# A change to a kernel

A Trainium2 kernel in raw Bass. Each change is traced through the code before it is run; then its result is given, and at the end why.

## The inputs

From the reference program:

~~~python
kernel_name = 'mk_gnn_resnorm_d2_gnn_r32_f093d8'
~~~

The reference program's inputs, by name, type and shape:

~~~text
x: float32 [50000, 128]
src: int32 [75000]
dst: int32 [75000]
L0_gnn_Wl0: float32 [128, 128]
L0_gnn_Wr0: float32 [128, 128]
L0_gnn_att0: float32 [128]
L0_gnn_b0: float32 [128]
L0_gnn_Wl1: float32 [128, 128]
L0_gnn_Wr1: float32 [128, 128]
L0_gnn_att1: float32 [128]
L0_gnn_b1: float32 [128]
L0_gnn_Wl2: float32 [128, 128]
L0_gnn_Wr2: float32 [128, 128]
L0_gnn_att2: float32 [128]
L0_gnn_b2: float32 [128]
L1_gnn_W1: float32 [128, 128]
L1_gnn_b1: float32 [128]
L1_gnn_WA: float32 [128, 128]
L1_gnn_WB: float32 [4, 128]
L1_gnn_W2: float32 [128, 256]
L1_gnn_b2: float32 [128]
~~~

## The kernel

This version passes the check below. Parts that the changes do not touch are left out, as marked.

~~~python
import concourse.bass as bass
from concourse import mybir
from contextlib import ExitStack
F32 = mybir.dt.float32
I32 = mybir.dt.int32
ALU = mybir.AluOpType
ACT = mybir.ActivationFunctionType
AX = mybir.AxisListType
P = 128
D = 128
N = 50000
E = 75000
MIX = 4
K = 8
COLS = -(-E // (P * 2 * K)) * 2 * K
CHUNKS = COLS // K
# ... lines 17 to 23 left out
TAIL = N - P * NJ
BIG = 1.0e30
SKIP = 65536.0
PAIRS = COLS // 2
KP = K // 2
# ... lines 29 to 32 left out
SLOPE = 0.2
class Chain:
    def __init__(self, eng, sem):
        self.eng, self.sem, self.n = eng, sem, 0
    def link(self, ins):
        self.n += 1
        ins.then_inc(self.sem, 1)
        self.eng.wait_ge(self.sem, self.n)
    def mark(self, ins):
        self.n += 1
        ins.then_inc(self.sem, 1)
        return self.n
    def after(self, n):
        if n is not None:
            self.eng.wait_ge(self.sem, n)
    def settle(self):
        self.eng.wait_ge(self.sem, self.n)
    def restart(self):
        self.eng.sem_inc(self.sem, 1)
# ... lines 52 to 54 left out
def run_bodies(eng, count, body):
    body(0, first=True, last=False)
    with eng.Fori(1, count - 1, 1) as i:
        body(i, first=False, last=False)
    body(count - 1, first=False, last=True)
def build(nc, t, out):
    ctx = ExitStack()
    with ctx:
        def sb(name, shape, dt=F32):
            return ctx.enter_context(nc.sbuf_tensor(name, shape, dt))
        def sem(name):
            return ctx.enter_context(nc.semaphore(name))
# ... lines 67 to 81 left out
        wbt = sb("wbt", [P, MIX])
        w2t = sb("w2t", [P, 2, D])
        b1_col = sb("b1_col", [P, 1])
        edge_dst = sb("edge_dst", [P, COLS + 2])
# ... lines 86 to 93 stand in the diff
        head = sb("head", [P, COLS])
        count = sb("count", [P, COLS + 1])
        inv_count = sb("inv_count", [P, COLS])
        first_node = sb("first_node", [P, 1], I32)
        own_row = sb("own_row", [P, 1], I32)
        fix_idx = sb("fix_idx", [P, 1], I32)
# ... lines 100 to 102 left out
        run_sum = sb("run_sum", [P, COLS + 1])
        wide = sb("wide", [P, COLS])
        with ExitStack() as scope:
            edge_in = scope.enter_context(nc.sbuf_tensor("edge_in", [P, COLS + 2], I32))
            src_in = scope.enter_context(nc.sbuf_tensor("src_in", [P, COLS], I32))
# ... lines 108 to 112 left out
            both, only, dst_diff, pair_dst = (scope.enter_context(nc.sbuf_tensor(name, [P, PAIRS], F32))
                                              for name in ("both", "only", "dst_diff", "pair_dst"))
# ... lines 115 to 129 left out
            with nc.Block() as block:
# ... lines 131 to 152 left out
                def _(act):
                    with nc.allow_non_contiguous_dma(reason="biases, a word for each partition"):
                        for l in range(3):
                            act.dma_start(wlr[:, l, 0:D], t[f"L0_gnn_Wl{l}"]).then_inc(weights_in, 16)
                            act.dma_start(wlr[:, l, D:2 * D], t[f"L0_gnn_Wr{l}"]).then_inc(weights_in, 16)
                            act.dma_start(att[:, l, :], t[f"L0_gnn_att{l}"].unsqueeze(0).broadcast_to([P, D])).then_inc(weights_in, 16)
                            act.dma_start(gat_bias[:, l:l + 1], t[f"L0_gnn_b{l}"].unsqueeze(1)).then_inc(weights_in, 16)
                        act.dma_start(b1_col[:, :], t["L1_gnn_b1"].unsqueeze(1)).then_inc(weights_in, 16)
                    act.dma_start(b2_rows[:, :], t["L0_gnn_b2"].unsqueeze(0).broadcast_to([P, D])).then_inc(weights_in, 16)
                    act.dma_start(ob_rows[:, :], t["L1_gnn_b2"].unsqueeze(0).broadcast_to([P, D])).then_inc(weights_in, 16)
# ... lines 163 to 187 left out
                def _(dve):
                    chain = Chain(dve, setup_chain)
                    dve.memset(edge_in[:, :], N).then_inc(padded, 1)
                    dve.memset(src_in[:, :], 0).then_inc(padded, 1)
# ... lines 192 to 203 stand in the diff
                    chain.link(dve.tensor_tensor(wide[:, :], here, after, ALU.is_equal))
                    chain.link(dve.scalar_tensor_tensor(scatter_idx[:, :], wide[:, :], SKIP, here, ALU.mult, ALU.add))
                    chain.link(dve.tensor_copy(first_dst[:, :], edge_dst[:, 1:2]))
                    chain.link(dve.tensor_scalar(wide[:, :], wide[:, :], -1.0, 1.0, ALU.mult, ALU.add))
                    chain.link(dve.scalar_tensor_tensor(head[:, :], here, first_dst[:, 0:1], wide[:, :], ALU.is_equal, ALU.mult))
                    chain.link(dve.tensor_reduce(small[:, 0:1], head[:, :], AX.X, ALU.add))
                    chain.link(dve.tensor_scalar(small[:, 1:2], small[:, 0:1], -SKIP, SKIP, ALU.mult, ALU.add))
                    chain.mark(dve.tensor_tensor(fix_idx[:, :], first_dst[:, :], small[:, 1:2], ALU.add))
                    chain.mark(dve.tensor_scalar(first_node[:, :], first_dst[:, :], float(N - 1), None, ALU.min))
                    def pairs(ap):
# ... lines 214 to 224 stand in the diff
                    dve.wait_ge(consts_made, 4)
                    chain.link(dve.tensor_reduce(small[:, 2:3], tri[:, :], AX.X, ALU.add))
                    chain.link(dve.tensor_scalar(small[:, 3:4], small[:, 2:3], 2.0, float(DUMP), ALU.mult, ALU.add))
# ... lines 228 to 233 stand in the diff
                    chain.link(dve.tensor_tensor(only[:, :], head_a, head_b, ALU.add))
                    chain.link(dve.tensor_scalar(both[:, :], both[:, :], -1.0, 1.0, ALU.mult, ALU.add))
                    chain.link(dve.tensor_tensor(only[:, :], only[:, :], both[:, :], ALU.mult))
                    chain.link(dve.tensor_scalar(dst_diff[:, :], pair_dst[:, :], -1.0, small[:, 4:5], ALU.mult, ALU.add))
                    chain.link(dve.tensor_tensor(dst_diff[:, :], dst_diff[:, :], only[:, :], ALU.mult))
                    chain.mark(dve.tensor_tensor(pair_idx[:, :], pair_dst[:, :], dst_diff[:, :], ALU.add))
                    chain.link(dve.tensor_reduce(small[:, 5:6], only[:, :], AX.X, ALU.add))
# ... lines 241 to 245 left out
                    chain.link(dve.tensor_tensor_scan(count[:, 1:COLS + 1], cont[:, :], wide[:, :], 0.0, ALU.mult, ALU.add))
                    chain.mark(dve.reciprocal(inv_count[:, :], count[:, 1:COLS + 1]))
# ... lines 248 to 272 left out
        with ExitStack() as scope:
            mixing_pass(nc, scope, hidden, agg_table,
                        dict(ident=ident, gather_idx=gather_idx, scatter_idx=scatter_idx, cont=cont,
# ... lines 276 to 280 left out
def gather(pool, dst, table, idx):
    return pool.indirect_dma_start(dst, None, table[:, :], bass.IndirectOffsetOnAxis(ap=idx, axis=0))
def scatter(pool, table, idx, rows):
    return pool.indirect_dma_start(table[:, :], bass.IndirectOffsetOnAxis(ap=idx, axis=0), rows, None,
                                   bounds_check=N - 1, oob_is_err=False)
def scatter_block(pool, table, idx, rows):
    return pool.indirect_dma_start(table[:, :], bass.IndirectOffsetOnAxis(ap=idx, axis=0), rows, None)
class GatSignals:
    def __init__(self, sem):
# ... lines 290 to 292 left out
        self.seed_projected = sem("seed_projected")
        self.idx_staged = sem("idx_staged")
        self.gathered = [sem(f"gathered{s}") for s in range(2)]
        self.turned = sem("turned")
# ... lines 297 to 303 stand in the diff
        self.part_ready = sem("part_ready")
        self.outs_ready = sem("outs_ready")
        self.scattered = sem("scattered")
        self.chain = sem("chain")
        self.pool_passed = sem("pool_passed")
        self.dve_passed = sem("dve_passed")
# ... lines 310 to 312 left out
        self.fix_pe = sem("fix_pe")
        self.fix_act = sem("fix_act")
def gat_layer(nc, scope, sg, l, table_in, table_out, w, att_rows, bias, c):
    def sb(name, shape, dt=F32):
        return scope.enter_context(nc.sbuf_tensor(f"g{l}_{name}", shape, dt))
    def ps(name):
        return scope.enter_context(nc.psum_tensor(f"g{l}_{name}", [P, 512], F32))
# ... lines 320 to 326 stand in the diff
    grown = sb("grown", [P, 2 * K])
    inv_sum = sb("inv_sum", [P, K])
    old_share = [sb(f"old_share{s}", [P, K]) for s in range(2)]
# ... lines 330 to 341 stand in the diff
    diag = sb("diag", [P, 2 * P])
    share = sb("share", [P, P + 1])
    share_t = sb("share_t", [P, P])
    fixed = sb("fixed", [P, D])
# ... lines 346 to 350 left out
    BODIES = CHUNKS // 2
    DONE, TURNS = l * CHUNKS, l * BODIES
    STAGED = l * (CHUNKS // 4 * 4 + 4)
    with nc.Block() as block:
        @block.gpsimd
        def _(pool):
            gather(pool, rows[1][:, 0, :], table_in, c["first_node"][:, 0:1]).then_inc(sg.seed_gathered, 16)
            pool.wait_ge(sg.idx_staged, STAGED + 1)
            scatter(pool, table_out, c["fix_idx"][:, 0:1], fixed[:, :]).then_inc(sg.fix_scattered, 16)
            def step(v):
                if v.live(0):
                    n, s, r = v.chunk(0), v.slot(0, 2), v.slot(0, 4)
                    if not isinstance(n, int) or n >= 2:
                        pool.wait_ge(sg.turned, (n + (DONE - 1)) * 2)
                    elif n == 1:
                        pool.wait_ge(sg.seed_turned, l + 1)
                    pool.wait_ge(sg.idx_staged, n + (STAGED + 1))
                    pool.sem_inc(sg.pool_passed, 1)
                if v.live(4):
                    pool.wait_ge(sg.outs_ready, v.chunk(4) + (DONE + 1))
                    pool.sem_inc(sg.pool_passed, 1)
                    if isinstance(v.chunk(4), int) and v.chunk(4) == 0:
                        pool.wait_ge(sg.fix_scattered, 16 * (2 * l + 1))
                for j in range(KP):
                    if v.live(4):
                        n, s = v.chunk(4), v.slot(4, 2)
                        if not (isinstance(n, int) and n == 0 and j == 0):
                            pool.wait_ge(sg.scattered, n * (16 * KP) + (DONE * KP + j) * 16)
                            pool.sem_inc(sg.pool_passed, 1)
                        scatter_block(pool, table_out, sidx[s][:, j:j + 1],
                                      blocks[s][:, j, :, :].rearrange("p a d -> p (a d)")).then_inc(sg.scattered, 16)
                    if v.live(0):
                        s, r = v.slot(0, 2), v.slot(0, 4)
                        for k in (2 * j, 2 * j + 1):
                            gather(pool, rows[s][:, k, :], table_in, gidx[r][:, k:k + 1]).then_inc(sg.gathered[s], 16)
            pipeline(pool, CHUNKS, 4, 4, 4, step)
            pool.wait_ge(sg.scattered, 16 * KP * (DONE + CHUNKS))
        @block.tensor
        def _(pe):
            pe.wait_ge(sg.seed_gathered, 16 * (l + 1))
            pe.transpose(ps_b[0][:, 0:P], rows[1][:, 0, :], c["ident"][:, :]).then_inc(sg.seed_turned, 1)
            pe.wait_ge(sg.seed_evacuated, l + 1)
            pe.matmul(ps_b[0][:, P:2 * P], rows_t[0][:, 0:P], w[:, D:2 * D], start=True, stop=True).then_inc(sg.seed_projected, 1)
            def body(i, first, last):
                for s in range(2):
                    n = i * 2 + s
                    at = n + DONE
                    pe.wait_ge(sg.gathered[s], (i + (TURNS + 1)) * (16 * K))
                    for h in range(2):
                        if not (first and s == 0):
                            pe.wait_ge(sg.evacuated, at * 2 - 1 + h)
                        for k in range(4):
                            ins = pe.transpose(ps_t[h][:, k * P:(k + 1) * P], rows[s][:, 4 * h + k, :], c["ident"][:, :])
                        ins.then_inc(sg.turned, 1)
                    for j in range(4):
                        if j % 2 == 0:
                            pe.wait_ge(sg.evacuated, at * 2 + 1 + j // 2)
                        if not (first and s == 0):
                            pe.wait_ge(sg.xlr_ready, at * 4 - 3 + j)
                        for k in range(2):
                            kk = (2 * j + k) % 4
                            ins = pe.matmul(ps_x[j][:, k * 2 * D:(k + 1) * 2 * D],
                                            rows_t[j // 2][:, kk * P:(kk + 1) * P], w, start=True, stop=True)
                        ins.then_inc(sg.projected, 1)
            run_bodies(pe, BODIES, body)
        @block.scalar
        def _(act):
            act.wait_ge(sg.seed_turned, l + 1)
            activate(act, rows_t[0][:, 0:P], ps_b[0][:, 0:P]).then_inc(sg.seed_evacuated, 1)
            def evacuate(n, s, full):
                for h in range(2):
                    act.wait_ge(sg.turned, (n + DONE) * 2 + 1 + h)
                    if full:
                        act.wait_ge(sg.projected, (n + DONE) * 4 - 2 + 2 * h)
                    elif h == 0:
                        act.wait_ge(sg.seed_projected, l + 1)
                    activate(act, rows_t[h][:, :], ps_t[h][:, :]).then_inc(sg.evacuated, 1)
                for j in range(4):
                    act.wait_ge(sg.projected, (n + DONE) * 4 + 1 + j)
                    act.activation(xlr[s][:, 2 * j:2 * j + 2, :], ps_x[j][:, :].rearrange("p (a b) -> p a b", a=2),
                                   ACT.Copy).then_inc(sg.xlr_ready, 1)
            evacuate(0, 0, False)
            def body(i, first, last):
                for s in range(2):
# ... lines 435 to 442 stand in the diff
                    act.activation(grown[:, :], drop[:, :], ACT.Exp).then_inc(sg.grown_ready, 1)
                    for k in range(K):
                        act.wait_ge(sg.share_ready, at + 1)
                        act.activation(part[:, k, :], xlr[s][:, k, 0:D], ACT.Copy,
                                       scale=new_share[:, k:k + 1]).then_inc(sg.part_ready, 1)
            run_bodies(act, BODIES, body)
        @block.vector
        def _(dve):
# ... lines 451 to 507 stand in the diff
                new_chunk, old_chunk = v.live(0), v.live(1)
# ... lines 509 to 602 stand in the diff
                done.clear()
            pipeline(dve, CHUNKS, 4, 1, 4, step, settle)
            dve.wait_ge(sg.outs_ready, DONE + CHUNKS)
    with nc.Block() as block:
# ... lines 607 to 614 left out
        def _(dve):
            chain = Chain(dve, sg.chain)
            own_max, own_sum, top, own_share, total, inv = (st[:, j:j + 1] for j in range(6))
            last_max, last_sum = c["run_max"][:, COLS:COLS + 1], c["run_sum"][:, COLS:COLS + 1]
            chain.mark(dve.tensor_scalar(diag[:, 0:P], c["ident"][:, :], last_max, None, ALU.mult))
            chain.settle()
# ... lines 621 to 623 left out
            chain.link(dve.tensor_tensor(c["wide"][:, :], c["run_sum"][:, 1:COLS + 1], c["head"][:, :], ALU.mult))
            chain.link(dve.tensor_reduce(own_sum, c["wide"][:, :], AX.X, ALU.add))
            dve.wait_ge(sg.fix_pe, 3 * l + 1)
            chain.link(dve.tensor_tensor(share[:, 0:P], ps_b[1][:, 0:P], c["take_pen"][:, :], ALU.add))
# ... lines 628 to 630 left out
            chain.settle()
            dve.tensor_scalar(share[:, 0:P], share[:, 0:P], top, None, ALU.subtract).then_inc(sg.fix_dve, 1)
            dve.wait_ge(sg.fix_act, l + 1)
            chain.mark(dve.tensor_tensor(share[:, 0:P], share[:, 0:P], ps_b[1][:, P:2 * P], ALU.mult))
# ... lines 635 to 638 left out
            chain.link(dve.reciprocal(inv, total))
            chain.link(dve.tensor_tensor(own_share, own_share, inv, ALU.mult))
            dve.tensor_scalar(share[:, 0:P], share[:, 0:P], inv, None, ALU.mult).then_inc(sg.fix_dve, 1)
            dve.wait_ge(sg.fix_pe, 3 * l + 2)
            dve.tensor_copy(share_t[:, :], ps_b[0][:, 0:P]).then_inc(sg.fix_dve, 1)
            dve.wait_ge(sg.fix_pe, 3 * l + 3)
            dve.wait_ge(sg.fix_gathered, 16 * (l + 1))
            dve.scalar_tensor_tensor(fixed[:, :], fixed[:, :], own_share, ps_b[1][:, 2 * P:3 * P],
# ... lines 647 to 652 left out
        @block.tensor
        def _(pe):
            pe.wait_ge(sg.fix_dve, 5 * l + 1)
            pe.matmul(ps_b[1][:, 0:2 * P], c["ones"][:, :], diag[:, :], start=True, stop=True).then_inc(sg.fix_pe, 1)
# ... lines 657 to 663 stand in the diff
    def chunk(self, lag):
        return self.i * self.unroll + (self.u - lag)
    def slot(self, lag, ring):
        return (self.u - lag) % ring
    def turn(self, lag, ring):
        return self.i * (self.unroll // ring) + (self.u - lag) // ring
    def live(self, lag):
        n = self.chunk(lag)
        return not isinstance(n, int) or 0 <= n < self.total
def pipeline(eng, total, unroll, lags, ring, step, after=None):
    first = -(-(lags + ring) // unroll)
    last = total // unroll
    def group(i, steps):
        for u in range(steps):
            step(Step(i, u, unroll, total))
        if after:
            after()
    for i in range(first):
        group(i, unroll)
    with eng.Fori(first, last, 1) as i:
        group(i, unroll)
    for v in range(last * unroll, total + lags, unroll):
        group(v // unroll, min(unroll, total + lags - v))
def wait(eng, sem, value):
    if not isinstance(value, int) or value > 0:
# ... lines 689 to 693 left out
def node_rows(table, n, store=False):
    if is_tail(n):
        lo = N - TAIL if store else N - P
# ... lines 697 to 700 left out
class RowNorm:
# ... lines 702 to 719 left out
    def squares(self, act, v, lag=0):
# ... lines 721 to 723 left out
        for j in range(k):
            ins = act.activation(self.sq[:, r, j, :], self.rows[r][:, j, :], ACT.Square,
                                 bias=self.neg_mean[r][:, j:j + 1], accum_out=self.sq_sum[r][:, j:j + 1])
        ins.then_inc(self.sq_ready, 1)
# ... lines 728 to 737 left out
    def normalise(self, dve, chain, v):
        n, r, k = v.chunk(2), v.slot(2, self.ring), node_cols(v.chunk(2))
        dve.wait_ge(self.rstd_ready, n + 1)
        for j in range(k):
            ins = dve.tensor_scalar(self.rows[r][:, j, :], self.rows[r][:, j, :], self.neg_mean[r][:, j:j + 1],
# ... lines 743 to 746 left out
        ins.then_inc(self.y_ready, 1)
def node_pass_hidden(nc, scope, x, gat_out, normed, hidden, c):
    def sb(name, shape, dt=F32):
        return scope.enter_context(nc.sbuf_tensor(f"nh_{name}", shape, dt))
    def ps(name):
        return scope.enter_context(nc.psum_tensor(f"nh_{name}", [P, 512], F32))
    def sem(name):
        return scope.enter_context(nc.semaphore(f"nh_{name}"))
    R = 8
# ... lines 756 to 763 left out
    ps_y, ps_h, ps_b = ([ps(f"{name}{s}") for s in range(2)] for name in ("ps_y", "ps_h", "ps_b"))
# ... lines 765 to 776 left out
    chain_sem = sem("chain")
    with nc.Block() as block:
# ... lines 779 to 800 left out
        def _(pool):
            pool.memset(norm.half[:, :], -0.5).then_inc(biased, 1)
            pool.wait_ge(biased, 1)
            def step(v):
                if v.live(0):
                    n, r, k = v.chunk(0), v.slot(0, L), node_cols(v.chunk(0))
                    pool.wait_ge(loaded[r], (v.turn(0, L) + 1) * 32)
# ... lines 808 to 814 left out
        def _(dve):
            chain = Chain(dve, chain_sem)
            def step(v):
                if v.live(0):
                    n, r, q, k = v.chunk(0), v.slot(0, R), v.slot(0, L), node_cols(v.chunk(0))
                    dve.wait_ge(biased, n + 2)
                    wait(dve, stored_y[r], v.turn(0, R) * 16)
# ... lines 822 to 831 left out
        def _(pe):
            def step(v):
                if v.live(3):
# ... lines 835 to 837 left out
                    for j in range(k):
                        ins = pe.transpose(ps_y[s][:, j * P:(j + 1) * P], y[r][:, j, :], c["ident"][:, :])
                    ins.then_inc(turned, 1)
# ... lines 841 to 845 left out
                if v.live(5):
# ... lines 847 to 849 left out
                    for j in range(k):
                        ins = pe.transpose(ps_b[s][:, j * P:(j + 1) * P], h_t[s][:, j * P:(j + 1) * P], c["ident"][:, :])
                    ins.then_inc(back, 1)
            pipeline(pe, total, L, 5, L, step)
        @block.scalar
        def _(act):
            def step(v):
# ... lines 857 to 868 left out
                if v.live(5):
                    n, r, s, k = v.chunk(5), v.slot(5, R), v.slot(5, 2), node_cols(v.chunk(5))
                    act.wait_ge(back, n + 1)
                    wait(act, stored_h[r], v.turn(5, R) * 16)
# ... lines 873 to 875 left out
def mixing_pass(nc, scope, hidden, agg_table, c):
    def sb(name, shape, dt=F32):
        return scope.enter_context(nc.sbuf_tensor(f"mx_{name}", shape, dt))
    def ps(name):
        return scope.enter_context(nc.psum_tensor(f"mx_{name}", [P, 512], F32))
    def sem(name):
        return scope.enter_context(nc.semaphore(f"mx_{name}"))
    R = 4
    K = KM
# ... lines 885 to 887 left out
    gidx = [sb(f"gidx{r}", [P, K], I32) for r in range(R)]
    sidx = [sb(f"sidx{r}", [P, K], I32) for r in range(R)]
# ... lines 890 to 907 left out
    ps_b = ps("ps_b")
    idx_staged = sem("idx_staged")
    gathered = [sem(f"gathered{r}") for r in range(R)]
# ... lines 911 to 921 left out
    mixed = sem("mixed")
    outs_ready = sem("outs_ready")
    scattered = [sem(f"scattered{r}") for r in range(R)]
    chain_sem = sem("chain")
    pool_passed = sem("pool_passed")
    fix_pe, fix_act, fix_dve, fix_scattered = sem("fix_pe"), sem("fix_act"), sem("fix_dve"), sem("fix_scattered")
    def heads(ap):
        return ap.rearrange("p (m d) -> p m d", m=MIX)
    with nc.Block() as block:
        @block.gpsimd
        def _(pool):
            def step(v):
                if v.live(0):
                    n, r = v.chunk(0), v.slot(0, R)
                    wait(pool, prod_ready, (n - (R - 1)) * K)
                    pool.wait_ge(idx_staged, n + 1)
                    pool.sem_inc(pool_passed, 1)
                    for k in range(K):
                        gather(pool, rows[r][:, k, :], hidden, gidx[r][:, k:k + 1]).then_inc(gathered[r], 16)
                if v.live(LATE):
                    n, r = v.chunk(LATE), v.slot(LATE, R)
                    pool.wait_ge(outs_ready, n + 1)
                    pool.sem_inc(pool_passed, 1)
                    for k in range(K):
                        scatter(pool, agg_table, sidx[r][:, k:k + 1], outs[r][:, k, :]).then_inc(scattered[r], 16)
            pipeline(pool, MCHUNKS, R, LATE, R, step)
            for r in range(R):
                pool.wait_ge(scattered[r], 16 * K * MCHUNKS // R)
        @block.tensor
        def _(pe):
            def step(v):
                if v.live(0):
                    n, r, s = v.chunk(0), v.slot(0, R), v.slot(0, 2)
                    pe.wait_ge(gathered[r], (v.turn(0, R) + 1) * (16 * K))
                    wait(pe, rows_t_ready, n - 1)
                    for k in range(K):
                        ins = pe.transpose(ps_t[s][:, k * P:(k + 1) * P], rows[r][:, k, :], c["ident"][:, :])
                    ins.then_inc(turned, 1)
# ... lines 960 to 964 left out
                if v.live(2):
# ... lines 966 to 968 left out
                    for k in range(K):
                        ins = pe.matmul(ps_m[s][:, k * MIX:(k + 1) * MIX], up_t[s][:, k * P:(k + 1) * P],
                                        c["wbt"][:, :], start=True, stop=True)
                    ins.then_inc(mix_done, 1)
                if v.live(3):
# ... lines 974 to 976 left out
                    for k in range(K):
                        ins = pe.matmul(ps_own[:, :], head_diag[s][:, k, :], agg[s][:, k, :],
# ... lines 979 to 982 left out
        def _(act):
            def step(v):
# ... lines 985 to 1007 left out
                if v.live(2):
                    n, s, r = v.chunk(2), v.slot(2, 2), v.slot(2, R)
                    act.wait_ge(mix_ready, n + 1)
                    for k in range(K):
                        wait(act, agg_ready, (n - 2) * K + (k + 1))
                        for m in range(MIX):
                            ins = act.activation(prod[s][:, k, m * D:(m + 1) * D], rows[r][:, k, :], ACT.Copy,
# ... lines 1015 to 1018 left out
        def _(dve):
# ... lines 1020 to 1023 left out
                dve.tensor_copy(gidx[n][:, :], c["gather_idx"][:, n * K:(n + 1) * K]).then_inc(idx_staged, 1)
            chain.settle()
            chain.restart()
            def prepare(v):
                n, s, r = v.chunk(2), v.slot(2, 2), v.slot(2, R)
                c0 = n * K
                now, new = bass.ds(c0, K), bass.ds(c0 + 1, K)
                dve.wait_ge(gathered[r], (v.turn(2, R) + 1) * (16 * K))
                dve.tensor_scalar(gidx[r][:, :], c["gather_idx"][:, bass.ds(c0 + R * K, K)], 0.0, None,
                                  ALU.add).then_inc(idx_staged, 1)
# ... lines 1034 to 1037 left out
                for m in range(MIX):
                    ins = dve.tensor_tensor_scan(mix_sum[:, m, new], c["cont"][:, now], mix[s][:, :, m],
# ... lines 1040 to 1048 left out
            def accumulate(v, k):
                n, s = v.chunk(2), v.slot(2, 2)
                prev = agg[1 - s][:, K - 1, :] if k == 0 else agg[s][:, k - 1, :]
# ... lines 1052 to 1054 left out
                dve.scalar_tensor_tensor(agg[s][:, k, :], prev, c["cont"][:, bass.ds(n * K + k, 1)], prod[s][:, k, :],
                                         ALU.mult, ALU.add).then_inc(agg_ready, 1)
            def contract(v, m):
# ... lines 1058 to 1063 left out
                for k in range(K):
                    if m == 0:
                        ins = dve.tensor_scalar(outs[r][:, k, :], act_agg[s][:, k, 0:D], mix_mean[s][:, k, 0:1],
                                                None, ALU.mult)
                    else:
                        ins = dve.scalar_tensor_tensor(outs[r][:, k, :], act_agg[s][:, k, m * D:(m + 1) * D],
# ... lines 1070 to 1120 left out
def node_pass_out(nc, scope, agg_table, hidden, normed, out, c):
    def sb(name, shape, dt=F32):
        return scope.enter_context(nc.sbuf_tensor(f"no_{name}", shape, dt))
    def ps(name):
        return scope.enter_context(nc.psum_tensor(f"no_{name}", [P, 512], F32))
    def sem(name):
        return scope.enter_context(nc.semaphore(f"no_{name}"))
    R = 4
# ... lines 1129 to 1144 left out
    chain_sem = sem("chain")
    with nc.Block() as block:
# ... lines 1147 to 1176 left out
        def _(pe):
            def step(v):
                if v.live(0):
                    n, r, s, k = v.chunk(0), v.slot(0, L), v.slot(0, 2), node_cols(v.chunk(0))
                    pe.wait_ge(loaded[r], (v.turn(0, L) + 1) * 48)
                    for a in range(2):
                        wait(pe, feat_ready, n * 2 - 3 + a)
                        for j in range(k):
                            ins = pe.transpose(ps_f[a][s][:, j * P:(j + 1) * P], parts[a][r][:, j, :], c["ident"][:, :])
                        ins.then_inc(turned, 1)
                if v.live(1):
# ... lines 1188 to 1190 left out
                    for j in range(k):
                        for a in range(2):
                            ins = pe.matmul(ps_o[s][:, j * P:(j + 1) * P], feat_t[a][s][:, j * P:(j + 1) * P],
# ... lines 1194 to 1243 left out
~~~

## The check

Each version is built for the chip and then run in the instruction-level simulator with its race detector on. The run must end, and the outputs must be finite and agree with the reference within bounds. A version can fail by a data race, a semaphore race, a deadlock, NaN or inf, wrong values, a read of memory that it has not written, or a refusal by the build. The simulator fills memory that was never written with NaN and refuses most reads of bytes that still belong to an earlier tile.

## Change 1, to the kernel above

~~~diff
--- before.py
+++ after.py
@@ -86,8 +86,8 @@
         gather_idx = sb("gather_idx", [P, COLS + 2 * K], I32)
         scatter_idx = sb("scatter_idx", [P, COLS], I32)
         pair_idx = sb("pair_idx", [P, PAIRS], I32)
-        pick = sb("pick", [P, 3, PAIRS], I32)
-        inherit = sb("inherit", [P, COLS], I32)
+        pick = sb("pick", [P, 3, PAIRS + 2 * KP], I32)
+        inherit = sb("inherit", [P, COLS + 2 * K], I32)
         cont = sb("cont", [P, COLS])
         pen = sb("pen", [P, COLS])
         mult = sb("mult", [P, COLS])
@@ -192,12 +192,14 @@
                     dve.memset(zeros[:, :], 0.0).then_inc(padded, 1)
                     dve.wait_ge(edges_in, 16 * 7)
                     chain.mark(dve.memset(gather_idx[:, COLS:COLS + 2 * K], 0))
+                    chain.mark(dve.memset(inherit[:, COLS:COLS + 2 * K], 0))
+                    chain.mark(dve.memset(pick[:, :, :], 0))
                     chain.mark(dve.memset(count[:, 0:1], 0.0))
                     chain.mark(dve.tensor_copy(gather_idx[:, 0:COLS], src_in[:, ::-1]))
                     chain.link(dve.tensor_copy(edge_dst[:, :], edge_in[:, ::-1]))
                     here, before, after = edge_dst[:, 1:COLS + 1], edge_dst[:, 0:COLS], edge_dst[:, 2:COLS + 2]
                     chain.link(dve.tensor_tensor(cont[:, :], here, before, ALU.is_equal))
-                    chain.mark(dve.tensor_copy(inherit[:, :], cont[:, :]))
+                    chain.mark(dve.tensor_copy(inherit[:, 0:COLS], cont[:, :]))
                     chain.link(dve.tensor_scalar(mult[:, :], cont[:, :], -1.0, 2.0, ALU.mult, ALU.add))
                     chain.link(dve.memset(cont[:, 0:1], 0.0))
                     chain.link(dve.tensor_scalar(pen[:, :], cont[:, :], 1.0, BIG, ALU.subtract, ALU.mult))
@@ -214,11 +216,10 @@
                         p2 = ap.rearrange("p (c t) -> p c t", t=2)
                         return p2[:, :, 0], p2[:, :, 1]
                     (end_a, end_b), (dst_a, dst_b), (head_a, head_b) = pairs(wide[:, :]), pairs(here), pairs(head[:, :])
-                    chain.mark(dve.tensor_copy(pick[:, 1, :], end_a))
-                    chain.mark(dve.tensor_copy(pick[:, 2, :], end_b))
                     chain.link(dve.tensor_tensor(both[:, :], end_a, end_b, ALU.mult))
-                    chain.mark(dve.tensor_scalar(pick[:, 0, :], both[:, :], -1.0, 1.0, ALU.mult, ALU.add))
+                    chain.mark(dve.tensor_scalar(pick[:, 0, KP:KP + PAIRS], both[:, :], -1.0, 1.0, ALU.mult, ALU.add))
                     chain.link(dve.tensor_tensor(only[:, :], end_a, both[:, :], ALU.subtract))
+                    chain.mark(dve.tensor_copy(pick[:, 1, KP:KP + PAIRS], only[:, :]))
                     chain.link(dve.tensor_tensor(dst_diff[:, :], dst_a, dst_b, ALU.subtract))
                     chain.link(dve.tensor_tensor(dst_diff[:, :], dst_diff[:, :], only[:, :], ALU.mult))
                     chain.link(dve.tensor_tensor(pair_dst[:, :], dst_b, dst_diff[:, :], ALU.add))
@@ -228,6 +229,7 @@
                     chain.link(dve.tensor_scalar(small[:, 4:5], small[:, 2:3], 2.0, float(ALONE), ALU.mult, ALU.add))
                     chain.link(dve.tensor_tensor(only[:, :], only[:, :], end_b, ALU.add))
                     chain.link(dve.tensor_scalar(only[:, :], only[:, :], -1.0, 1.0, ALU.mult, ALU.add))
+                    chain.mark(dve.tensor_copy(pick[:, 2, KP:KP + PAIRS], only[:, :]))
                     chain.link(dve.tensor_scalar(dst_diff[:, :], pair_dst[:, :], -1.0, small[:, 3:4], ALU.mult, ALU.add))
                     chain.link(dve.tensor_tensor(dst_diff[:, :], dst_diff[:, :], only[:, :], ALU.mult))
                     chain.link(dve.tensor_tensor(pair_dst[:, :], pair_dst[:, :], dst_diff[:, :], ALU.add))
@@ -297,7 +299,7 @@
         self.evacuated = sem("evacuated")
         self.projected = sem("projected")
         self.xlr_ready = sem("xlr_ready")
-        self.summed = sem("summed")
+        self.xr_taken = sem("xr_taken")
         self.drop_ready = sem("drop_ready")
         self.grown_ready = sem("grown_ready")
         self.share_ready = sem("share_ready")
@@ -320,7 +322,6 @@
     rows = [sb(f"rows{s}", [P, K, D]) for s in range(2)]
     rows_t = [sb(f"rows_t{h}", [P, 4 * P]) for h in range(2)]
     xlr = [sb(f"xlr{s}", [P, K, 2 * D]) for s in range(2)]
-    xr_kept = sb("xr_kept", [P, D])
     mixed = sb("mixed", [P, K, D])
     score = sb("score", [P, K])
     drop = sb("drop", [P, 2 * K])
@@ -330,12 +331,12 @@
     new_share = sb("new_share", [P, K])
     tmp = sb("tmp", [P, K])
     part = sb("part", [P, K, D])
-    second = sb("second", [P, KP, D])
+    carry = sb("carry", [P, D])
     blocks = [sb(f"blocks{s}", [P, KP, 2, D]) for s in range(2)]
     gidx = [sb(f"gidx{r}", [P, K], I32) for r in range(4)]
     sidx = [sb(f"sidx{s}", [P, KP], I32) for s in range(2)]
-    picked = sb("picked", [P, 3, KP], I32)
-    mask = sb("mask", [P, K], I32)
+    picked = sb("picked", [P, 3, 4 * KP], I32)
+    mask = sb("mask", [P, 4 * K], I32)
     ps_t = [ps(f"ps_t{h}") for h in range(2)]
     ps_x = [ps(f"ps_x{j}") for j in range(4)]
     ps_b = [ps(f"ps_b{j}") for j in range(2)]
@@ -435,8 +436,8 @@
                     n = i * 2 + s
                     at = n + DONE
                     if not (last and s == 1):
+                        act.wait_ge(sg.xr_taken, at + 1)
                         if not (first and s == 0):
-                            act.wait_ge(sg.summed, at)
                             act.wait_ge(sg.part_ready, at * K)
                         evacuate(n + 1, 1 - s, True)
                     act.wait_ge(sg.drop_ready, at + 1)
@@ -451,57 +452,67 @@
             chain = Chain(dve, sg.chain)
             chain.mark(dve.memset(c["run_max"][:, 0:1], -BIG))
             chain.mark(dve.memset(c["run_sum"][:, 0:1], 0.0))
-            chain.mark(dve.memset(second[:, KP - 1, :], 0.0))
+            chain.mark(dve.memset(carry[:, :], 0.0))
             chain.mark(dve.memset(blocks[1][:, KP - 1, 0, :], 0.0))
             chain.link(dve.memset(fixed[:, :], 0.0))
             for r in range(4):
                 dve.tensor_copy(gidx[r][:, :], c["gather_idx"][:, r * K:(r + 1) * K]).then_inc(sg.idx_staged, 1)
             dve.wait_ge(sg.seed_projected, l + 1)
-            chain.mark(dve.tensor_copy(xr_kept[:, :], ps_b[0][:, P:2 * P]))
+            chain.mark(dve.tensor_copy(xlr[1][:, K - 1, D:2 * D], ps_b[0][:, P:2 * P]))
             chain.settle()
             chain.restart()
             run_max, run_sum = c["run_max"], c["run_sum"]
             done = {}
             def inherit_xr(v, k):
                 s = v.slot(0, 2)
-                prev = xr_kept[:, :] if k == 0 else xlr[s][:, k - 1, D:2 * D]
-                chain.after(done.get("xr"))
-                done["xr"] = chain.mark(dve.copy_predicated(xlr[s][:, k, D:2 * D],
-                                                            mask[:, k:k + 1].broadcast_to([P, D]), prev))
+                prev = xlr[1 - s][:, K - 1, D:2 * D] if k == 0 else xlr[s][:, k - 1, D:2 * D]
+                if k == 1:
+                    dve.wait_ge(sg.xr_taken, v.chunk(0) + (DONE + 1))
+                elif k > 1:
+                    chain.after(done["xr"])
+                m = v.u * K + k
+                ins = dve.copy_predicated(xlr[s][:, k, D:2 * D], mask[:, m:m + 1].broadcast_to([P, D]), prev)
+                if k == 0:
+                    ins.then_inc(sg.xr_taken, 1)
+                else:
+                    done["xr"] = chain.mark(ins)
             def state(v, k):
                 n, s, j = v.chunk(1), v.slot(1, 2), k // 2
-                if k % 2 == 0:
-                    prev, to = second[:, (j - 1) % KP, :], blocks[s][:, j, 1, :]
-                else:
-                    prev, to = blocks[s][:, j, 1, :], second[:, j, :]
+                def place(k):
+                    return carry[:, :] if k in (-1, K - 1) else blocks[s][:, k // 2, 1 - k % 2, :]
                 dve.wait_ge(sg.part_ready, n * K + (DONE * K + k + 1))
                 chain.after(done.get("state"))
-                done["state"] = chain.mark(dve.scalar_tensor_tensor(to, prev, old_share[s][:, k:k + 1], part[:, k, :],
-                                                                    ALU.mult, ALU.add))
-            def choose(v, j, part_of):
-                if not v.live(1):
-                    return
-                s = v.slot(1, 2)
-                low, high = blocks[s][:, j, 0, :], blocks[s][:, j, 1, :]
-                kept = blocks[1 - s][:, KP - 1, 0, :] if j == 0 else blocks[s][:, j - 1, 0, :]
-                def where(row):
-                    return picked[:, row, j:j + 1].broadcast_to([P, D])
-                if part_of == 0:
-                    chain.after(done.get("low"))
-                    done["copied"] = chain.mark(dve.tensor_copy(low, kept))
-                elif part_of == 1:
-                    chain.after(done["copied"])
-                    done["first"] = chain.mark(dve.copy_predicated(low, where(1), high))
-                elif part_of == 2:
-                    chain.after(done["first"])
-                    done["high"] = chain.mark(dve.copy_predicated(high, where(0), kept))
-                else:
-                    chain.after(done["first"])
-                    if j == KP - 1:
-                        chain.after(done["high"])
-                    ins = dve.copy_predicated(low, where(2), second[:, j, :])
-                    if j < KP - 1:
-                        done["low"] = chain.mark(ins)
+                done["state"] = chain.mark(dve.scalar_tensor_tensor(place(k), place(k - 1), old_share[s][:, k:k + 1],
+                                                                    part[:, k, :], ALU.mult, ALU.add))
+            def chosen(v, row, lo, hi):
+                at = v.u * KP
+                return picked[:, row, at + lo:at + hi].unsqueeze(2).broadcast_to([P, hi - lo, D])
+            def place_last(v):
+                if v.live(1):
+                    chain.after(done["state"])
+                    done["last"] = chain.mark(dve.tensor_copy(blocks[v.slot(1, 2)][:, KP - 1, 0, :], carry[:, :]))
+            def take_first(v):
+                if v.live(1):
+                    b = blocks[v.slot(1, 2)]
+                    chain.after(done["last"])
+                    done["first"] = chain.mark(dve.copy_predicated(b[:, :, 0, :], chosen(v, 1, 0, KP), b[:, :, 1, :]))
+            def take_kept(v, j):
+                if v.live(1):
+                    s = v.slot(1, 2)
+                    kept = blocks[1 - s][:, KP - 1, 0:1, :] if j == 0 else blocks[s][:, j - 1, 0:1, :]
+                    chain.after(done["first"] if j == 0 else done["kept"])
+                    done["kept"] = chain.mark(dve.copy_predicated(blocks[s][:, j, 0:1, :], chosen(v, 2, j, j + 1), kept))
+            def pair_up(v, lo, hi):
+                if v.live(1):
+                    s = v.slot(1, 2)
+                    kept = blocks[1 - s][:, KP - 1:KP, 0, :] if lo == 0 else blocks[s][:, lo - 1:hi - 1, 0, :]
+                    if lo == 0:
+                        chain.after(done["first"])
+                    else:
+                        chain.settle()
+                    ins = dve.copy_predicated(blocks[s][:, lo:hi, 1, :], chosen(v, 0, lo, hi), kept)
+                    if hi < KP:
+                        chain.mark(ins)
                     else:
                         ins.then_inc(sg.outs_ready, 1)
             def step(v):
@@ -509,94 +520,75 @@
                 n, s = v.chunk(0), v.slot(0, 2)
                 at = n + DONE
                 now, new = bass.ds(n * K, K), bass.ds(n * K + 1, K)
-                if new_chunk:
-                    dve.wait_ge(sg.gathered[s], (v.turn(0, 2) + (TURNS + 1)) * (16 * K))
-                    if not isinstance(n, int) or n < CHUNKS // 4 * 4:
-                        dve.tensor_scalar(gidx[v.slot(0, 4)][:, :], c["gather_idx"][:, bass.ds((n + 4) * K, K)], 0.0, None,
-                                          ALU.add).then_inc(sg.idx_staged, 1)
-                    chain.after(done.get("xr"))
-                    done["mask"] = chain.mark(dve.tensor_copy(mask[:, :], c["inherit"][:, now]))
                 if old_chunk:
                     m, q = v.chunk(1), v.slot(1, 2)
-                    if not isinstance(m, int) or m >= 2:
-                        dve.wait_ge(sg.scattered, (m + (DONE - 1)) * (16 * KP))
                     if not isinstance(m, int) or m >= 1:
                         dve.wait_ge(sg.outs_ready, m + DONE)
-                    chain.mark(dve.tensor_scalar(sidx[q][:, :], c["pair_idx"][:, bass.ds(m * KP, KP)], 0.0, None, ALU.add))
-                    done["picked"] = chain.mark(dve.tensor_copy(picked[:, :, :], c["pick"][:, :, bass.ds(m * KP, KP)]))
+                if v.u == 0:
+                    chain.mark(dve.tensor_scalar(mask[:, :], c["inherit"][:, bass.ds(n * K, 4 * K)], 0, None, ALU.add))
+                    chain.link(dve.tensor_scalar(picked[:, :, :], c["pick"][:, :, bass.ds(n * KP, 4 * KP)], 0, None, ALU.add))
                 if new_chunk:
                     dve.wait_ge(sg.xlr_ready, at * 4 + 4)
-                    chain.after(done["mask"])
                     dve.sem_inc(sg.dve_passed, 1)
                 for k in range(K):
                     if new_chunk:
                         inherit_xr(v, k)
                     if old_chunk:
+                        if k == 0 and (not isinstance(m, int) or m >= 2):
+                            dve.wait_ge(sg.scattered, (m + (DONE - 1)) * (16 * KP))
                         state(v, k)
                 if old_chunk:
-                    chain.after(done["state"])
+                    chain.mark(dve.tensor_scalar(sidx[q][:, :], c["pair_idx"][:, bass.ds(m * KP, KP)], 0.0, None, ALU.add))
+                place_last(v)
                 if new_chunk:
                     chain.after(done["xr"])
-                    done["kept"] = chain.mark(dve.tensor_copy(xr_kept[:, :], xlr[s][:, K - 1, D:2 * D]))
-                choose(v, 0, 0)
+                    summed = chain.mark(dve.tensor_tensor(mixed[:, :, :], xlr[s][:, :, 0:D], xlr[s][:, :, D:2 * D], ALU.add))
+                take_first(v)
                 if new_chunk:
-                    chain.after(done["kept"])
-                    dve.tensor_tensor(mixed[:, :, :], xlr[s][:, :, 0:D], xlr[s][:, :, D:2 * D], ALU.add).then_inc(sg.summed, 1)
-                choose(v, 0, 1)
-                if new_chunk:
-                    dve.wait_ge(sg.summed, at + 1)
-                    chain.mark(dve.scalar_tensor_tensor(mixed[:, :, :], mixed[:, :, :], SLOPE, mixed[:, :, :], ALU.mult, ALU.max))
-                    leaky = chain.n
-                choose(v, 0, 2)
+                    chain.after(summed)
+                    leaky = chain.mark(dve.scalar_tensor_tensor(mixed[:, :, :], mixed[:, :, :], SLOPE, mixed[:, :, :],
+                                                                ALU.mult, ALU.max))
+                take_kept(v, 0)
                 if new_chunk:
                     chain.after(leaky)
                     weighted = chain.mark(dve.tensor_tensor(mixed[:, :, :], mixed[:, :, :],
                                                             att_rows.unsqueeze(1).broadcast_to([P, K, D]), ALU.mult))
-                choose(v, 0, 3)
+                pair_up(v, 0, 1)
                 if new_chunk:
                     chain.after(weighted)
                     scored = chain.mark(dve.tensor_reduce(score[:, :], mixed[:, :, :], AX.X, ALU.add))
-                choose(v, 1, 0)
+                take_kept(v, 1)
                 if new_chunk:
                     if not isinstance(n, int) or n >= 1:
                         dve.wait_ge(sg.share_ready, at)
                     chain.after(scored)
                     top = chain.mark(dve.tensor_tensor_scan(run_max[:, new], c["pen"][:, now], score[:, :],
                                                             run_max[:, bass.ds(n * K, 1)], ALU.add, ALU.max))
-                choose(v, 1, 1)
+                take_kept(v, 2)
                 if new_chunk:
                     chain.after(top)
                     chain.mark(dve.tensor_tensor(drop[:, K:2 * K], score[:, :], run_max[:, new], ALU.subtract))
                     sunk = chain.mark(dve.tensor_tensor(tmp[:, :], run_max[:, now], c["pen"][:, now], ALU.add))
-                choose(v, 1, 2)
+                take_kept(v, 3)
                 if new_chunk:
                     chain.after(sunk)
                     dve.tensor_tensor(drop[:, 0:K], tmp[:, :], run_max[:, new], ALU.subtract).then_inc(sg.drop_ready, 1)
-                choose(v, 1, 3)
-                for part_of in range(3):
-                    choose(v, 2, part_of)
+                pair_up(v, 1, KP)
                 if new_chunk:
                     dve.wait_ge(sg.grown_ready, at + 1)
                     fresh = chain.mark(dve.tensor_tensor(grown[:, K:2 * K], grown[:, K:2 * K], c["mult"][:, now], ALU.mult))
-                choose(v, 2, 3)
-                if new_chunk:
+                    if not isinstance(n, int) or n < CHUNKS // 4 * 4:
+                        dve.wait_ge(sg.gathered[s], (v.turn(0, 2) + (TURNS + 1)) * (16 * K))
+                        dve.tensor_scalar(gidx[v.slot(0, 4)][:, :], c["gather_idx"][:, bass.ds((n + 4) * K, K)], 0.0, None,
+                                          ALU.add).then_inc(sg.idx_staged, 1)
                     chain.after(fresh)
                     total = chain.mark(dve.tensor_tensor_scan(run_sum[:, new], grown[:, 0:K], grown[:, K:2 * K],
                                                               run_sum[:, bass.ds(n * K, 1)], ALU.mult, ALU.add))
-                choose(v, 3, 0)
-                if new_chunk:
+                    chain.mark(dve.tensor_tensor(tmp[:, :], grown[:, 0:K], run_sum[:, now], ALU.mult))
                     chain.after(total)
-                    inverse = chain.mark(dve.reciprocal(inv_sum[:, :], run_sum[:, new]))
-                    carried = chain.mark(dve.tensor_tensor(tmp[:, :], grown[:, 0:K], run_sum[:, now], ALU.mult))
-                choose(v, 3, 1)
-                if new_chunk:
-                    chain.after(carried)
+                    chain.link(dve.reciprocal(inv_sum[:, :], run_sum[:, new]))
+                    dve.tensor_tensor(new_share[:, :], grown[:, K:2 * K], inv_sum[:, :], ALU.mult).then_inc(sg.share_ready, 1)
                     chain.mark(dve.tensor_tensor(old_share[s][:, :], tmp[:, :], inv_sum[:, :], ALU.mult))
-                choose(v, 3, 2)
-                if new_chunk:
-                    chain.settle()
-                    dve.tensor_tensor(new_share[:, :], grown[:, K:2 * K], inv_sum[:, :], ALU.mult).then_inc(sg.share_ready, 1)
-                choose(v, 3, 3)
             def settle():
                 chain.settle()
                 chain.restart()
@@ -657,7 +649,7 @@
             pe.wait_ge(sg.fix_dve, 5 * l + 3)
             pe.transpose(ps_b[0][:, 0:P], share[:, 0:P], c["ident"][:, :]).then_inc(sg.fix_pe, 1)
             pe.wait_ge(sg.fix_dve, 5 * l + 4)
-            pe.matmul(ps_b[1][:, 2 * P:3 * P], share_t[:, :], second[:, KP - 1, :], start=True, stop=True).then_inc(sg.fix_pe, 1)
+            pe.matmul(ps_b[1][:, 2 * P:3 * P], share_t[:, :], carry[:, :], start=True, stop=True).then_inc(sg.fix_pe, 1)
 class Step:
     def __init__(self, i, u, unroll, total):
         self.i, self.u, self.unroll, self.total = i, u, unroll, total
~~~

### Trace

1. Hunks, in order.
 - `pick` and `inherit` grow by 2*KP and 2*K columns.
 - Setup memsets the pads and all of `pick`. Row 0 holds not-both, row 1 holds only-a, row 2 holds neither, all offset by KP.
 - Semaphore `summed` becomes `xr_taken`.
 - `xr_kept` goes. `second` becomes `carry` [P, D]. `picked` and `mask` become four chunks wide.
 - ACT waits on `xr_taken` at+1.
 - DVE: the seed goes into `xlr[1][:, K-1, D:2D]`. `inherit_xr` is rewritten, as is `state` with `place`, and `choose` gives way to `place_last`, `take_first`, `take_kept` and `pair_up`.
 - `step`: staging of `gidx`, `sidx`, `mask` and `picked` moves, and the share tail is reordered.
 - The fix matmul reads `carry`.

2. Sizes. 75000/2048 rounds up to 37, so COLS = 592, CHUNKS = 74, PAIRS = 296, KP = 4, BODIES = 37. `pipeline(dve, 74, 4, 1, 4)` gives first = 2 and last = 18, with a tail group of min(4, 75-72) = 3 steps at i = 18. The wide read at n = 72 takes inherit 576..608, and the buffer has 592+16 = 608. The pick read takes 288..304, and the buffer has 304. The pads are memset, so every byte read is written. Chunk m = n0+u-1 reads picked at u*KP, which is pick column (m+1)*KP, matching the KP offset.

3. Setup values. `only` is end_a minus both when row 1 copies it, and 1-(only+end_b), that is neither, when row 2 copies it. Each copy is a mark, and the `link` calls that follow wait for the whole count before `only` is rewritten. The memset of `pick` precedes several links. Closed.

4. Is the selection the same as before? Old: low = b's sum if b ends, else a's if a ends, else kept; high = a's if both, else kept. New: low starts as b's sum (k odd sits in `blocks[j,0]`, k = 7 comes from `carry`). `take_first` puts a's where only a ends, `take_kept` puts the previous low where neither ends, and `pair_up` puts the previous low in high where not both. `pair_up(v, 0, 1)` waits for `done["first"]`, so high was read first. `pair_up(v, 1, KP)` settles after all four `take_kept`. The values agree.

5. `blocks` and `carry` reuse. `state` k = 0 waits for `scattered` at (m+DONE-1)*64, so chunk m-2, in the same slot, has been read out. The previous `pair_up` is covered by `wait_ge(sg.outs_ready, m + DONE)`. `carry` is rewritten at k = 7, and its copy by `place_last` was awaited in `take_first`. `sidx` is marked before the settle that precedes the `outs_ready` increment, so the scatter sees it.

6. Can ACT overwrite an xr still needed? `evacuate(n+1)` writes slot 1-s after `xr_taken` >= n+1. That count comes from chunk n's k = 0 copy, the last reader of the slot's column K-1. The add into `mixed` for n-1 was awaited by `chain.after(summed)` before that copy was issued, and the ACT part reads by `part_ready` at*K. At n = 0 the seed in `xlr[1]` is read by k = 0 before evacuate(1). Each layer adds 74 to `xr_taken`, equal to the step in DONE.

7. Deadlock? DVE step n k = 0 needs xlr of chunk n, evacuated in ACT trip n-1 (or before the loop). The evacuation in ACT trip n needs, of DVE step n, only that k = 0. Staging for n+4 at the end of step n precedes pool's wait for idx n+5. Pool's scatter of chunk m-2 needs `outs_ready` from DVE step m-1, and DVE waits on it at step m+1. `turned` asks for chunks already transposed. No cycle shows.

8. The wide `mask` and `picked` writes at u = 0 follow the group's settle. Their last unchained reader, the final `pair_up`, is awaited by `outs_ready`. A `link` follows both writes, so readers are ordered.

9. The share tail. `tmp` and `total` are marks; `chain.after(total)` and the `link` on `inv_sum` cover both. Then `new_share` increments `share_ready`, and after it comes `chain.mark(dve.tensor_tensor(old_share[s][:, :], tmp[:, :], inv_sum[:, :], ALU.mult))`. The old code marked `old_share` first and ran `chain.settle()` before `new_share`, so `share_ready` and every later `part_ready` implied that `old_share` had been written. That settle is removed. What now stands before the first read?

10. Take n = 4 (i = 1, u = 0), s = 0. `old_share[0]` is issued last in step 4; `after()` settles only at the group's end. Step 5 (u = 1): m = 4, q = 0.
 - `outs_ready` m+DONE is chunk 3's final `pair_up`, issued before the tail.
 - The u == 0 block with its `link` is skipped.
 - `xlr_ready` comes from ACT.
 - `inherit_xr` k = 0 has no chain wait.
 - `scattered` concerns chunk 2.
 - `state(v, 0)` waits for `part_ready` 4*8+1, which follows `share_ready` from `new_share`, issued before `old_share`.
 - `chain.after(done.get("state"))` is the mark of chunk 3's k = 7, well below the `old_share` mark.
 Then it reads `old_share[0][:, 0:1]` as the pointer scalar. No awaited count includes the write.

11. Could issue order on the Vector queue cover it? The Trainium skill's VectorE page states that the per-op drain does not make a same-engine read-after-write safe, and reports a [P,1] scalar operand read stale. It also says that one intervening op removed the staleness on silicon, and the k = 0 `copy_predicated` does intervene. That is a measurement of timing; no semaphore edge orders the write. The k = 0 copy's own `xr_taken` is awaited only at k = 1, after this read. From k = 1 on, `done["state"]` lies above the mark. At u = 0 the settle covers it. So the gap recurs at u = 1, 2, 3 of each full group and at u = 1, 2 of the tail group, first at step 1 for chunk 0.

12. Remaining places. `new_share` rewriting is safe because `state` k = 7 awaited all the part reads. `tmp` is rewritten by `sunk` after later chain waits. `carry` feeds the fix matmul after the block ends.

13. Forecast. Values, bounds and progress hold. The uncovered access is the write of `old_share[s]` against the k = 0 `state` read in the next step, on every schedule, since no semaphore joins them. The race detector should report it. The remaining doubt is whether it accepts same-queue order with an instruction between.

Verdict before the run: it fails with a data race (chance of passing: 17 in 100).

### Result

The version failed with a data race.

~~~text
RaceCondition: Single-core race (core 0)
READ(run_sum) without proper synchronization with prior op WRITE(run_sum) which is DVE instruction #91, but this READ is only synchronized with DVE instructions through #89.
Prior Instruction I-1503 : DVE TensorScalarPtr wait:S[gat_chain]>=17 out=[dt.float32@run_sum_set+1:[[593, 128], [1, 8]]] in=[dt.float32@g0_grown_set:[[16, 128], [1, 8]], dt.float32@run_sum_set:[[593, 128], [1, 1]], dt.float32@g0_grown_set+8:[[16, 128], [1, 8]]] op0=AluOpType.mult reverse0=False op1=AluOpType.add reverse1=False apply_transpose=False is_tensor_scalar_addr=False is_scalar_tensor_tensor=True is_tensor_tensor_scan=True negate_second_output=False  update:S[gat_chain]++1
Current Instruction I-1504 : DVE TensorTensor out=[dt.float32@g0_tmp_set:[[8, 128], [1, 8]]] in=[dt.float32@g0_grown_set:[[16, 128], [1, 8]], dt.float32@run_sum_set:[[593, 128], [1, 8]]] op=AluOpType.mult  update:S[gat_chain]++1
~~~

## Trying a fix

The message names a fault that the trace did not reach: step 9 calls `tmp` covered. I-1503 is the `run_sum` scan; it waits for `gat_chain` at 17 and writes eight words from column 1. I-1504, the `tmp` product, reads eight words from column 0. `now` and `new` overlap in seven columns. I-1504 is synchronized only through DVE instruction 89, while the write is 91. The change moved `chain.after(total)` behind the product, so it guards the reciprocal only. A repair must put that wait before the product. The same slip stands below: `old_share` is written after `share_ready` and read by the next step's first `state`, as steps 9 and 10 show. Marking `old_share` first, with a settle before `new_share`, covers every such reader at one place.

~~~diff
--- before.py
+++ after.py
@@ -585,9 +585,10 @@
                     total = chain.mark(dve.tensor_tensor_scan(run_sum[:, new], grown[:, 0:K], grown[:, K:2 * K],
                                                               run_sum[:, bass.ds(n * K, 1)], ALU.mult, ALU.add))
+                    chain.after(total)
                     chain.mark(dve.tensor_tensor(tmp[:, :], grown[:, 0:K], run_sum[:, now], ALU.mult))
-                    chain.after(total)
                     chain.link(dve.reciprocal(inv_sum[:, :], run_sum[:, new]))
+                    chain.mark(dve.tensor_tensor(old_share[s][:, :], tmp[:, :], inv_sum[:, :], ALU.mult))
+                    chain.settle()
                     dve.tensor_tensor(new_share[:, :], grown[:, K:2 * K], inv_sum[:, :], ALU.mult).then_inc(sg.share_ready, 1)
-                    chain.mark(dve.tensor_tensor(old_share[s][:, :], tmp[:, :], inv_sum[:, :], ALU.mult))
             def settle():
                 chain.settle()
~~~

The product now follows the awaited scan, the `link` on the reciprocal covers `tmp` and `inv_sum`, and the settle completes `old_share` before the next step's `state`. The number of marks is unchanged, no memory is added, and the new wait concerns only earlier Vector work, so it adds no cycle. The first run stopped in the share tail of the first step, so it did not reach the overlapped steps, the reads of `picked` or the later `xr_taken` handovers; a recount of their waits found them closed. Chance of passing: 84 in 100.

The patched version passed the check.

The pass, in the simulator and not on a chip, confirms that the two waits together suffice; neither hunk half was tested alone. The patch cures the fault but orders more than needed: `new_share` now waits for `old_share`, which gives up the change's earlier `share_ready`. "so it guards the reciprocal only" is false: the misplaced `chain.after(total)` also stood before `new_share` and `old_share`. The printed code shows no further place to mend.

## Why change 1 failed

The failing tail marks the scan `total` and issues the `tmp` product directly behind it, with the wait only after that read. The deciding rule, from the message and the VectorE page of the Trainium skill, is that a Vector read after a Vector write, with no explicit drain between, needs a semaphore wait. Before the change, `chain.after(total)` stood ahead of both `inverse` and `carried`, so the scan was complete before `run_sum[:, now]` was read.

A chip would likely be harmed (not run). The skill page reports stale reads between consecutive DVE ops with no semaphore and names one intervening op as a remedy; here nothing intervenes.

The `old_share` gap is real by the same rule, though no run reported it. The old `chain.settle()` before `new_share` protected it, because `share_ready`, and through it `part_ready`, then followed the write of `old_share`.

The trace in hindsight. Right outcome, wrong cause first: steps 9 to 11 rest the forecast on `old_share`, while the reported pair is the scan and `tmp` in step 0, before `old_share` is read in step 1. Step 9 is false: "`chain.after(total)` and the `link` on `inv_sum` cover both". The wait follows the `tmp` instruction, so it cannot order that read of `run_sum`. Step 13's "The uncovered access is the write of `old_share[s]`" is false, since `tmp` is a second one and is met earlier. Step 13's doubt, whether the detector accepts same-queue order with an instruction between, stays open: the reported pair is adjacent, the first run stopped there, and the patched version orders `old_share` as well.

To carry over. When a change reorders Vector instructions, check each one's inputs against the last awaited count at its own place. A wait placed after a reader protects only the instructions behind it, and shifted slices such as `now` and `new` of one buffer overlap.
